# A change to a kernel

A Trainium2 kernel in Tile for eight cores. Each change is traced through the code before it is run; then its result is given, and at the end why.

## The inputs

From the reference program:

~~~python
kernel_name = 'mk_adj_resnorm_d1_adj_r2_9a4d7a'
_drawn_inputs = setup_float32
def setup_float32(seed: int=0):
    np.random.seed(seed)
    _w = jnp.asarray
    def _rec_inputs():
        import jax
        import jax.numpy as jnp
        _gk = jax.random.key(0)
        x = -0.0005207 + 1.001 * jax.random.normal(jax.random.fold_in(_gk, 1), (8, 1024, 64), jnp.float32)
        _a = jax.random.bernoulli(jax.random.fold_in(_gk, 2), 0.0078125, (1024, 1024))
        _a = jnp.logical_or(_a, jnp.swapaxes(_a, -1, -2))
        _a = jnp.logical_or(_a, jnp.eye(1024, dtype=bool))
        _af = _a.astype(jnp.float32)
        _af = _af * jax.random.uniform(jax.random.fold_in(_gk, 3), (1024, 1024), jnp.float32, 0.05, 1)
        adj = _af
        return (x, adj)
    x, adj = _rec_inputs()
    def _L0_gnn_setup():
        import jax, jax.numpy as jnp
        import numpy as np
        B, N, C_IN, C_OUT = (16, 1024, 64, 64)
        key = jax.random.key(0)
        ks = jax.random.split(key, 7)
        scale = 1.0 / np.sqrt(C_IN)
        return {'x': jax.random.normal(ks[0], (B, N, C_IN), dtype=jnp.float32), 'adj': jax.random.uniform(ks[1], (N, N), dtype=jnp.float32), 'Wq': jax.random.normal(ks[2], (C_OUT, C_IN), dtype=jnp.float32) * scale, 'bq': jax.random.normal(ks[3], (C_OUT,), dtype=jnp.float32) * scale, 'Wk': jax.random.normal(ks[4], (C_OUT, C_IN), dtype=jnp.float32) * scale, 'bk': jax.random.normal(ks[5], (C_OUT,), dtype=jnp.float32) * scale, 'Wv': jax.random.normal(ks[6], (C_OUT, C_IN), dtype=jnp.float32) * scale}
    _L0_gnn_all = _L0_gnn_setup()
    _L0_gnn_in = {k: v for k, v in _L0_gnn_all.items() if k in ('Wq', 'bq', 'Wk', 'bk', 'Wv')}
    del _L0_gnn_all
    return {'x': x, 'adj': adj, 'L0_gnn_Wq': _L0_gnn_in['Wq'], 'L0_gnn_bq': _L0_gnn_in['bq'], 'L0_gnn_Wk': _L0_gnn_in['Wk'], 'L0_gnn_bk': _L0_gnn_in['bk'], 'L0_gnn_Wv': _L0_gnn_in['Wv']}
def setup_float32(seed=0):
    import zlib
    import numpy as np
    out = dict(_drawn_inputs(seed))
    spreads = {}
    factors = {}
    for name, (base, spread) in spreads.items():
        noise = np.random.default_rng([zlib.crc32(name.encode()), seed]).standard_normal(out[name].shape)
        drawn = base * np.exp(spread * noise) if base else spread * noise
        out[name] = jnp.asarray(drawn.astype(out[name].dtype))
    for name, factor in factors.items():
        out[name] = (out[name] * factor).astype(out[name].dtype)
    return out
def setup_inputs():
    return {k: jnp.asarray(v).astype(jnp.bfloat16) for k, v in setup_float32(0).items()}
~~~

## The kernel

This version passes the check below.

~~~python
from concourse import bass, mybir
from concourse.replica_groups import get_dma_mask_from_physical, logical_to_physical_core_id
from concourse.libnrt import PhysicalAddress
BF = mybir.dt.bfloat16
F32 = mybir.dt.float32
ALU = mybir.AluOpType
ACT = mybir.ActivationFunctionType
AX = mybir.AxisListType
ENG = mybir.EngineType
def input_shard_spec():
    return {}
def route_to_rank0(arm):
    dst = logical_to_physical_core_id(arm.logical - arm.logical % 8)
    return PhysicalAddress.from_phys(dst), get_dma_mask_from_physical(arm.pa.phys, dst)
def batch_of(rank):
    return rank & 1 | (rank & 2) << 1 | (rank & 4) >> 1
def kernel(tc, ins, outs):
    nc = tc.nc
    LIMIT = 1e30
    VECTOR_SUMS = (0, 1)
    out = outs[0]
    x, adj = ins["x"], ins["adj"]
    wq_d, wk_d, wv_d, bk_d = (ins["L0_gnn_" + n] for n in ("Wq", "Wk", "Wv", "bk"))
    groups = [list(range(8))]
    with (
        tc.sbuf_pool(name="sb", bufs=1) as sb,
        tc.psum_pool(name="ps_s", bufs=3) as ps_s,
        tc.psum_pool(name="ps_m", bufs=2) as ps_m,
    ):
        xb = sb.tile([128, 8, 64], BF, name="xb")
        adjr = sb.tile([128, 1024], BF, name="adjr")
        X = sb.tile([128, 8, 8, 64], BF, name="X")
        w = sb.tile([128, 3, 64], BF, name="w")
        bk = sb.tile([128, 1], BF, name="bk")
        nc.scalar.dma_start(out=w[0:64, 1], in_=wq_d[:, :])
        adj_v = adj.rearrange("(p r) k -> r p k", r=8)
        for arm in tc.SwitchCoreId([ENG.SP], n=128):
            rank = arm.logical % 8
            nc.sync.dma_start(out=xb[:], in_=x[batch_of(rank)].rearrange("(p t) c -> p t c", t=8))
            nc.sync.dma_start(out=w[0:64, 0], in_=wk_d[:, :])
            nc.sync.dma_start(out=bk[0:64], in_=bk_d[:].unsqueeze(1))
            nc.sync.dma_start(out=adjr[:], in_=adj_v[rank])
        for i in (0, 2, 1, 3):
            b = batch_of(2 * i)
            nc.sync.dma_start(out=X[:, 2 * i:2 * i + 2], in_=x.rearrange("b (p t) c -> p b t c", t=8)[:, b:b + 2])
        ident = sb.tile([128, 128], BF, name="ident")
        nc.gpsimd.memset(ident[:], 0.0)
        nc.gpsimd.affine_select(out=ident[:], in_=ident[:], compare_op=ALU.not_equal, fill=1.0,
                                base=0, pattern=[[-1, 128]], channel_multiplier=1)
        cen = sb.tile([64, 64], BF, name="cen")
        nc.gpsimd.memset(cen[:], -1.0 / 64)
        nc.gpsimd.affine_select(out=cen[:], in_=cen[:], compare_op=ALU.not_equal, fill=63.0 / 64,
                                base=0, pattern=[[-1, 64]], channel_multiplier=1)
        cen2 = sb.tile([128, 128], BF, name="cen2")
        nc.gpsimd.memset(cen2[:], 0.0)
        nc.gpsimd.memset(cen2[0:64, 0:64], -1.0 / 64)
        nc.gpsimd.memset(cen2[64:128, 64:128], -1.0 / 64)
        nc.gpsimd.affine_select(out=cen2[:], in_=cen2[:], compare_op=ALU.not_equal, fill=63.0 / 64,
                                base=0, pattern=[[-1, 128]], channel_multiplier=1)
        sq = [sb.tile([128, 4, 65], F32, name=f"sq{h}") for h in range(2)]
        for h in range(2):
            nc.gpsimd.memset(sq[h][:, :, 64], 1e-5)
        nc.gpsimd.dma_start(out=w[0:64, 2], in_=wv_d[:, :])
        wvc = sb.tile([128, 128], BF, name="wvc")
        nc.gpsimd.memset(wvc[:], 0.0)
        warm = sb.tile([128, 512], BF, name="warm")
        ones = sb.tile([128, 128], BF, name="ones")
        nc.gpsimd.memset(ones[:], 1.0)
        M = sb.tile([128, 128], BF, name="M")
        gb = sb.tile([128, 1], F32, name="gb")
        xT = sb.tile([128, 512], BF, name="xT")
        gT = sb.tile([128, 1024], BF, name="gT")
        aT = sb.tile([128, 8, 128], BF, name="aT")
        tsend = sb.tile([128, 8, 64], BF, name="tsend")
        tT = sb.tile([128, 2, 128], BF, name="tT")
        td = sb.tile([128, 4, 64], BF, name="td")
        eps = sb.tile([128, 1], F32, name="eps")
        nc.gpsimd.memset(eps[:], 1e-5)
        tlast = sb.tile([128, 64], F32, name="tlast")
        trecv = sb.tile([128, 8, 64], BF, name="trecv")
        P = sb.tile([128, 8, 1024], BF, name="P")
        nmax = sb.tile([128, 8], F32, name="nmax")
        rsum = sb.tile([128, 8], F32, name="rsum")
        rinv = sb.tile([128, 8], F32, name="rinv")
        ts = sb.tile([128, 8, 64], BF, name="ts")
        copy = sb.tile([128, 1024], BF, name="copy")
        junk = sb.tile([128, 1024], BF, name="junk")
        S = {}
        def scores(r):
            if r not in S:
                S[r] = ps_s.tile([128, 1024], F32, tag="S", name="S")
            at = 128 * (0, 1, 4, 5, 2, 3, 6, 7)[r]
            for h in range(2):
                rows = slice(64 * h, 64 * h + 64)
                nc.tensor.matmul(S[r][:, 512 * h:512 * h + 512], lhsT=gT[rows, at:at + 128], rhs=xT[rows, :],
                                 start=True, stop=True)
        def rowmax(r):
            nc.vector.tensor_reduce(nmax[:, r:r + 1], S[r][:, 0:128], axis=AX.X, op=ALU.max, negate=True)
        def exps(r):
            nc.scalar.activation(P[:, r], S[r][:], ACT.Exp, bias=nmax[:, r:r + 1],
                                 accum_out=None if r in VECTOR_SUMS else rsum[:, r:r + 1])
        def rowsum(r):
            nc.vector.tensor_scalar(out=junk[:], in0=P[:, r], scalar1=1.0, scalar2=0.0, op0=ALU.mult, op1=ALU.add,
                                    accum_out=rsum[:, r:r + 1])
        def scale(eng, r):
            eng.tensor_scalar(out=ts[:, r], in0=trecv[:, r], scalar1=rinv[:, r:r + 1], scalar2=None, op0=ALU.mult)
        def norm(eng, r0, r1):
            nc.vector.reciprocal(rinv[:, r0:r1], rsum[:, r0:r1])
            for r in range(r0, r1):
                scale(eng, r)
        def pv(r, last=3, lhs=ts, rhs=None):
            for h in range(2):
                nc.tensor.matmul(U[64 * h:64 * h + 64, :], lhsT=lhs[:, r], rhs=(P[:, r] if rhs is None else rhs)[:, 512 * h:512 * h + 512],
                                 start=r == 0, stop=r == last)
        with tc.manual_schedule(engines={ENG.PE, ENG.Activation, ENG.DVE}):
            nc.scalar.preload_act_table_set("natural_log_exp_and_others")
            nc.vector.memset(warm[:], 0.0)
            pz = ps_m.tile([128, 512], F32, tag="m", name="pz")
            def fill(dst, n, cols=512):
                for _ in range(n):
                    nc.tensor.matmul(dst[:, 0:cols], lhsT=warm[:, 0:128], rhs=warm[:, 0:cols], start=True, stop=True)
            fill(pz[:], 4)
            fill(pz[:], 1, 256)
            px = [ps_s.tile([128, 2, 512], BF, tag="S", name=f"px{i}") for i in range(2)]
            def transpose_x(i):
                for t in range(4):
                    half = slice(64 * (t // 2), 64 * (t // 2) + 64)
                    nc.tensor.transpose(px[i][half, 0, 128 * (t % 2):128 * (t % 2) + 128], xb[:, 4 * i + t], ident[:])
                nc.vector.tensor_copy(out=xT[:, 256 * i:256 * i + 256], in_=px[i][:, 0, 0:256])
            transpose_x(0)
            pm = ps_s.tile([128, 2, 512], F32, tag="S", name="pm")
            for h in range(2):
                half = slice(64 * h, 64 * h + 64)
                nc.tensor.matmul(pm[half, 0, 0:64], lhsT=w[0:64, 0], rhs=w[0:64, 1], start=True, stop=True)
            nc.scalar.copy(M[:].rearrange("p (a b) -> p a b", a=2), pm[:, 0, 0:64].unsqueeze(1).broadcast_to([128, 2, 64]))
            transpose_x(1)
            for h in range(2):
                half = slice(64 * h, 64 * h + 64)
                nc.tensor.matmul(pm[half, 1, 0:1], lhsT=w[0:64, 1], rhs=bk[0:64], start=True, stop=True)
            nc.scalar.copy(gb[:], pm[:, 1, 0:1])
            pg0 = ps_m.tile([128, 512], F32, tag="m", name="pg0")
            nc.tensor.matmul(pg0[:, 0:128], lhsT=M[0:64, :], rhs=xT[0:64, 0:128], start=True, stop=True)
            nc.vector.tensor_scalar(out=gT[:, 0:128], in0=pg0[:, 0:128], scalar1=gb[:], scalar2=None, op0=ALU.add)
            pg = [ps_s.tile([128, 512], F32, tag="S", name=f"pg{i + 1}") for i in range(2)]
            nc.tensor.matmul(pg[0][:, 0:384], lhsT=M[0:64, :], rhs=xT[0:64, 128:512], start=True, stop=True)
            nc.tensor.matmul(pg[1][:], lhsT=M[64:128, :], rhs=xT[64:128, :], start=True, stop=True)
            nc.vector.tensor_scalar(out=gT[:, 128:512], in0=pg[0][:, 0:384], scalar1=gb[:], scalar2=None, op0=ALU.add)
            nc.scalar.activation(gT[:, 512:1024], pg[1][:], ACT.Identity, bias=gb[:])
            nc.tensor.matmul(pg0[:, 128:256], lhsT=gT[0:64, 0:128], rhs=xT[0:64, 0:128], start=True, stop=True)
            nc.vector.tensor_reduce(nmax[:, 0:1], pg0[:, 128:256], axis=AX.X, op=ALU.max, negate=True)
            scores(0)
            ad = adjr[:].rearrange("p (q t) -> p t q", t=8)
            pa = []
            def transpose_adj(i):
                pa.append(ps_m.tile([128, 4, 128], BF, tag="m", name=f"pa{i}"))
                for t in range(4):
                    nc.tensor.transpose(pa[i][:, t], ad[:, 4 * i + t], ident[:])
            exps(0)
            scores(1)
            rowmax(1)
            scores(2)
            exps(1)
            transpose_adj(0)
            rowmax(2)
            rowsum(0)
            nc.vector.tensor_copy(out=aT[:, 0:4], in_=pa[0][:])
            transpose_adj(1)
            nc.vector.tensor_copy(out=aT[:, 4:8], in_=pa[1][:])
            pt = [ps_m.tile([128, 512], F32, tag="m", name=f"pt{i}") for i in range(2)]
            part = [slice(0, 6), slice(6, 8)]
            def tmat(i):
                for t in range(8):
                    nc.tensor.matmul(pt[i][:, 0:64 * (part[i].stop - part[i].start)], lhsT=aT[:, t], rhs=X[:, part[i], t, :],
                                     start=t == 0, stop=t == 7)
            def evacuate_t(i):
                nc.vector.tensor_copy(out=tsend[:, part[i]].rearrange("p r f -> p (r f)"),
                                      in_=pt[i][:, 0:64 * (part[i].stop - part[i].start)])
            scores(3)
            rowmax(3)
            exps(2)
            scores(4)
            rowsum(1)
            rowmax(4)
            exps(3)
            tmat(0)
            nc.vector.reciprocal(rinv[:, 0:1], rsum[:, 0:1])
            nc.vector.tensor_scalar(out=copy[:], in0=P[:, 0], scalar1=rinv[:, 0:1], scalar2=None, op0=ALU.mult)
            evacuate_t(0)
            scores(5)
            rowmax(5)
            tmat(1)
            evacuate_t(1)
            with tc.collective(replica_groups=groups, shared_outs=[trecv[:]], sems=1) as cc:
                inc = cc.remote_dma_broadcast_einops(trecv[:], tsend[:], remote_sem=cc.sems[0],
                                                     rearrange="R P S F -> S P R F")
                cc.wait_inc(cc.sems[0], inc, acquire=[trecv[:]])
            pw = ps_m.tile([128, 512], F32, tag="m", name="pw")
            for h in range(2):
                half = slice(64 * h, 64 * h + 64)
                nc.tensor.matmul(pw[half, 0:64], lhsT=w[0:64, 2], rhs=cen[:], start=True, stop=True)
            scores(6)
            rowmax(6)
            exps(4)
            tt = ps_m.tile([128, 1024], BF, tag="m", name="tt")
            U = ps_m.tile([128, 512], F32, tag="m", name="U")
            tp = ps_m.tile([128, 4, 64], F32, tag="m", name="tp")
            halves = [slice(0, 64), slice(64, 128)]
            def residual(h):
                for c in range(2):
                    at = 128 * (2 * h + c)
                    for half in halves:
                        nc.tensor.matmul(po[h][half, c], lhsT=xT[:, at + half.start:at + half.stop], rhs=cen2[:],
                                         start=c == 0, stop=False, skip_group_check=True)
            nc.vector.reciprocal(rinv[:, 1:4], rsum[:, 1:4])
            nc.vector.reciprocal(rinv[:, 4:5], rsum[:, 4:5])
            exps(5)
            scores(7)
            rowmax(7)
            exps(6)
            po = [ps_s.tile([128, 2, 2, 64], F32, tag="S", name=f"po{h}") for h in range(2)]
            for h in range(2):
                half = slice(64 * h, 64 * h + 64)
                nc.vector.tensor_copy(out=wvc[half, half], in_=pw[half, 0:64])
            pv(0, lhs=trecv, rhs=copy)
            for j in range(2):
                for i in range(2):
                    nc.tensor.transpose(tt[halves[i], 128 * j:128 * j + 128], trecv[:, 4 + 2 * j + i], ident[:])
            scale(nc.vector, 1)
            scale(nc.gpsimd, 2)
            scale(nc.vector, 3)
            nc.vector.tensor_copy(out=tT[:].rearrange("p j m -> p (j m)"), in_=tt[:, 0:256])
            pv(1)
            pv(2)
            for j in range(2):
                for half in halves:
                    nc.tensor.matmul(tp[half, 2 * j:2 * j + 2].rearrange("p r f -> p (r f)"), lhsT=tT[:, j, half], rhs=wvc[:], start=True, stop=True)
            pv(3)
            residual(0)
            residual(1)
            exps(7)
            def direct(r, h):
                for c in range(2):
                    for l in range(2):
                        n = 512 * l + 128 * (2 * h + c)
                        nc.tensor.matmul(po[h][:, c, l], lhsT=P[:, r, n:n + 128], rhs=td[:, r - 4], start=False, stop=False, skip_group_check=True)
            def project(h):
                for c in range(2):
                    nc.tensor.matmul(po[h][:, c].rearrange("p l f -> p (l f)"), lhsT=uT[h][:, 128 * c:128 * c + 128], rhs=wvc[:],
                                     start=False, stop=False, skip_group_check=True)
            nc.vector.reciprocal(rinv[:, 5:7], rsum[:, 5:7])
            uT = [sb.tile([128, 256], BF, name=f"uT{h}") for h in range(2)]
            nc.vector.tensor_tensor(out=td[:, 0:3], in0=tp[:, 0:3], in1=rinv[:, 4:7].unsqueeze(2).broadcast_to([128, 3, 64]), op=ALU.mult)
            for r in range(4, 7):
                direct(r, 0)
            for h in range(2):
                nc.scalar.copy(uT[h][:], U[:, 256 * h:256 * h + 256])
            nc.vector.tensor_copy(out=tlast[:], in_=tp[:, 3])
            project(0)
            fine = sb.tile([128, 8], BF, name="fine")
            count = sb.tile([1, 1], mybir.dt.int32, name="count")
            safe = ps_s.tile([128, 1024], F32, tag="S", name="safe")
            nc.vector.reciprocal(rinv[:, 7:8], rsum[:, 7:8])
            nc.vector.tensor_scalar(out=fine[:], in0=rsum[:], scalar1=LIMIT, scalar2=None, op0=ALU.is_le)
            nc.vector.tensor_scalar(out=td[:, 3], in0=tlast[:], scalar1=rinv[:, 7:8], scalar2=None, op0=ALU.mult)
            direct(7, 0)
            nc.tensor.matmul(safe[:, 0:8], lhsT=ones[:], rhs=fine[:], start=True, stop=True)
            nc.vector.tensor_reduce(count[:], safe[0:1, 0:8], axis=AX.X, op=ALU.min)
            for r in range(4, 7):
                direct(r, 1)
            project(1)
            direct(7, 1)
            every = sb.tile([128, 2, 8, 256], BF, name="every")
            yo = [sb.tile([128, 256], BF, name=f"yo{h}") for h in range(2)]
            var = [sb.tile([128, 4], F32, name=f"var{h}") for h in range(2)]
            lnv = [sb.tile([128, 4], F32, name=f"lnv{h}") for h in range(2)]
            rstd = [sb.tile([128, 4], F32, name=f"rstd{h}") for h in range(2)]
            ov = out.rearrange("b (p h t) c -> h p b (t c)", h=2, t=4)
            with tc.collective(replica_groups=groups, shared_outs=[every[:]], sems=4) as cc:
                def squares(h):
                    return po[h][:].rearrange("p c l f -> p (c l) f")
                def variance(h):
                    nc.scalar.activation(sq[h][:, :, 0:64], squares(h), ACT.Square, scale=0.125)
                    nc.vector.tensor_reduce(var[h][:], sq[h][:], axis=AX.X, op=ALU.add)
                variance(0)
                variance(1)
                ok = nc.values_load(count[:], engines=[ENG.PE, ENG.Activation, ENG.DVE])
                with tc.If(ok < 128):
                    for r in range(8):
                        S[r] = safe
                        scores(r)
                        nc.vector.tensor_reduce(nmax[:, r:r + 1], safe[:], axis=AX.X, op=ALU.max, negate=True)
                        exps(r)
                        if r in VECTOR_SUMS:
                            rowsum(r)
                        norm(nc.vector, r, r + 1)
                        pv(r, last=7)
                    for h in range(2):
                        nc.scalar.copy(uT[h][:], U[:, 256 * h:256 * h + 256])
                        residual(h)
                        project(h)
                        for t in range(4):
                            nc.scalar.activation(sq[h][:, t, 0:64], squares(h)[:, t], ACT.Square, scale=0.125, accum_out=var[h][:, t:t + 1])
                        nc.scalar.activation(var[h][:], var[h][:], ACT.Identity, bias=eps[:])
                for h in range(2):
                    nc.scalar.activation(lnv[h][:], var[h][:], ACT.Ln)
                    nc.scalar.activation(rstd[h][:], lnv[h][:], ACT.Exp, scale=-0.5)
                    nc.vector.tensor_tensor(out=yo[h][:].rearrange("p (l c f) -> p c l f", l=2, c=2), in0=po[h][:],
                                            in1=rstd[h][:].rearrange("p (c l) -> p c l", c=2).unsqueeze(3).broadcast_to([128, 2, 2, 64]), op=ALU.mult)
                for arm in tc.SwitchCoreId([ENG.Pool, ENG.SP], n=128):
                    rank = arm.logical % 8
                    if not rank:
                        cc.wait_entry_barrier(synchronizes=[every[:]])
                    if rank:
                        pa0, mask = route_to_rank0(arm)
                        b = batch_of(rank)
                        for h in range(2):
                            cc.remote_dma(every[:, h, b], yo[h][:], remote_sem=cc.sems[b // 4 * 2 + h],
                                          pid=pa0.pnc, routing_id=pa0.rid, dma_engine_mask=mask)
                    else:
                        for h in range(2):
                            nc.sync.dma_start(out=ov[h][:, 0], in_=yo[h][:])
                        for k in range(2):
                            n_inc = 0
                            for s in range(1, 8):
                                if batch_of(s) // 4 == k:
                                    a = logical_to_physical_core_id(arm.logical + s)
                                    n_inc += get_dma_mask_from_physical(a, arm.pa.phys).bit_count()
                            slots = slice(4 * k + (k == 0), 4 * k + 4)
                            for h in range(2):
                                cc.wait_inc(cc.sems[2 * k + h], n_inc, acquire=[every[:, h, slots]])
                                nc.sync.dma_start(out=ov[h][:, slots], in_=every[:, h, slots])
~~~

## The check

Each version is built for the chip and then run in the instruction-level simulator with its race detector on. The run must end, and the outputs must be finite and agree with the reference within bounds. A version can fail by a data race, a semaphore race, a deadlock, NaN or inf, wrong values, a read of memory that it has not written, or a refusal by the build. The simulator fills memory that was never written with NaN and refuses most reads of bytes that still belong to an earlier tile. Tile gives a tile its slot at its first write; tiles of one tag take their slots in the order in which the code first writes them, while other ready work may be reordered; a deadlock over slots is found when the kernel is built.

## Change 1, to the kernel above

~~~diff
--- before.py
+++ after.py
@@ -76,6 +76,9 @@
         td = sb.tile([128, 4, 64], BF, name="td")
         eps = sb.tile([128, 1], F32, name="eps")
         nc.gpsimd.memset(eps[:], 1e-5)
+        shift = sb.tile([128, 1024], F32, name="shift")
+        euler = sb.tile([128, 1], F32, name="euler")
+        nc.gpsimd.memset(euler[:], 2.718281828)
         tlast = sb.tile([128, 64], F32, name="tlast")
         trecv = sb.tile([128, 8, 64], BF, name="trecv")
         P = sb.tile([128, 8, 1024], BF, name="P")
@@ -255,6 +258,7 @@
             for h in range(2):
                 nc.scalar.copy(uT[h][:], U[:, 256 * h:256 * h + 256])
             nc.vector.tensor_copy(out=tlast[:], in_=tp[:, 3])
+            direct(4, 1)
             project(0)
             fine = sb.tile([128, 8], BF, name="fine")
             count = sb.tile([1, 1], mybir.dt.int32, name="count")
@@ -265,7 +269,7 @@
             direct(7, 0)
             nc.tensor.matmul(safe[:, 0:8], lhsT=ones[:], rhs=fine[:], start=True, stop=True)
             nc.vector.tensor_reduce(count[:], safe[0:1, 0:8], axis=AX.X, op=ALU.min)
-            for r in range(4, 7):
+            for r in range(5, 7):
                 direct(r, 1)
             project(1)
             direct(7, 1)
@@ -278,32 +282,35 @@
             with tc.collective(replica_groups=groups, shared_outs=[every[:]], sems=4) as cc:
                 def squares(h):
                     return po[h][:].rearrange("p c l f -> p (c l) f")
-                def variance(h):
-                    nc.scalar.activation(sq[h][:, :, 0:64], squares(h), ACT.Square, scale=0.125)
+                for h in range(2):
+                    nc.scalar.activation(sq[h][:, :, 0:64], po[h][:].rearrange("p c l f -> p (c l) f"), ACT.Square, scale=0.125)
                     nc.vector.tensor_reduce(var[h][:], sq[h][:], axis=AX.X, op=ALU.add)
-                variance(0)
-                variance(1)
-                ok = nc.values_load(count[:], engines=[ENG.PE, ENG.Activation, ENG.DVE])
+                for h in range(2):
+                    nc.scalar.activation(lnv[h][:], var[h][:], ACT.Ln)
+                    nc.scalar.activation(rstd[h][:], lnv[h][:], ACT.Exp, scale=-0.5)
+                ok = nc.values_load(count[:], engines=[ENG.PE, ENG.Pool, ENG.DVE])
                 with tc.If(ok < 128):
                     for r in range(8):
                         S[r] = safe
                         scores(r)
                         nc.vector.tensor_reduce(nmax[:, r:r + 1], safe[:], axis=AX.X, op=ALU.max, negate=True)
-                        exps(r)
-                        if r in VECTOR_SUMS:
-                            rowsum(r)
+                        nc.vector.tensor_scalar(out=shift[:], in0=safe[:], scalar1=nmax[:, r:r + 1], scalar2=None, op0=ALU.add)
+                        nc.gpsimd.tensor_tensor(out=P[:, r], in0=euler[:].broadcast_to([128, 1024]), in1=shift[:], op=ALU.pow)
+                        rowsum(r)
                         norm(nc.vector, r, r + 1)
                         pv(r, last=7)
                     for h in range(2):
-                        nc.scalar.copy(uT[h][:], U[:, 256 * h:256 * h + 256])
+                        nc.vector.tensor_copy(out=uT[h][:], in_=U[:, 256 * h:256 * h + 256])
                         residual(h)
                         project(h)
-                        for t in range(4):
-                            nc.scalar.activation(sq[h][:, t, 0:64], squares(h)[:, t], ACT.Square, scale=0.125, accum_out=var[h][:, t:t + 1])
-                        nc.scalar.activation(var[h][:], var[h][:], ACT.Identity, bias=eps[:])
+                        flat = shift[:, 512 * h:512 * h + 256]
+                        square = shift[:, 512 * h + 256:512 * h + 512]
+                        nc.vector.tensor_copy(out=flat, in_=po[h][:].rearrange("p c l f -> p (c l f)"))
+                        nc.vector.tensor_tensor(out=square, in0=flat, in1=flat, op=ALU.mult)
+                        nc.vector.tensor_reduce(var[h][:], square.rearrange("p (g f) -> p g f", g=4), axis=AX.X, op=ALU.add)
+                        nc.vector.tensor_scalar(out=var[h][:], in0=var[h][:], scalar1=1.0 / 64, scalar2=1e-5, op0=ALU.mult, op1=ALU.add)
+                        nc.gpsimd.tensor_scalar(out=rstd[h][:], in0=var[h][:], scalar1=-0.5, scalar2=None, op0=ALU.pow)
                 for h in range(2):
-                    nc.scalar.activation(lnv[h][:], var[h][:], ACT.Ln)
-                    nc.scalar.activation(rstd[h][:], lnv[h][:], ACT.Exp, scale=-0.5)
                     nc.vector.tensor_tensor(out=yo[h][:].rearrange("p (l c f) -> p c l f", l=2, c=2), in0=po[h][:],
                                             in1=rstd[h][:].rearrange("p (c l) -> p c l", c=2).unsqueeze(3).broadcast_to([128, 2, 2, 64]), op=ALU.mult)
                 for arm in tc.SwitchCoreId([ENG.Pool, ENG.SP], n=128):
~~~

### Trace

1. The hunks in order.
- Hunk 1 adds `shift` [128,1024] F32 (4096 bytes per partition), `euler` [128,1] F32, and a Pool memset of `euler`.
- Hunk 2 adds `direct(4, 1)` before `project(0)`: matmuls into `po[1]` reading `P[:, 4]` and `td[:, 0]`.
- Hunk 3 shortens the later loop to `range(5, 7)`.
- Hunk 4 inlines `variance`, moves Ln/Exp on `var`, `lnv`, `rstd` ahead of the `If`, changes `values_load` engines from Activation to Pool, and rewrites the recovery branch with Pool `pow` and DVE copies. The Ln/Exp after the `If` are gone.

2. Space. SBUF per partition in the old kernel: xb 1024, adjr 2048, X 8192, P 16384, copy and junk 4096, gT 2048, aT 2048, xT 1024, every 8192, sq 2080, and small tiles of a few KiB more. That is near 60 KiB, and 4 KiB more stays far under the 208 KiB usable. Closed.

3. Does `direct(4, 1)` run in the right accumulation state? `po[1]` is [128,2,2,64] F32, 1024 bytes, in a single bank of its slot. `residual(1)` issues `start=c == 0` over both partition halves, before `exps(7)`. At c=0 each half's matmul clears bits over its two quadrants of the bank and overwrites columns 0..127; at c=1 bits for columns 128..255 are clear, so they overwrite. `direct(4,1)` follows with start=False and adds. PE starts and completes matmuls in program order. `td[:, 0]` is written by the DVE `tensor_tensor` to `td[:, 0:3]` before `direct(4, 0)` in the text, so the writer precedes. `P[:, 4]` was written by `exps(4)`.

4. Is each contribution to `po[1]` counted once? r=4 in the new place, r=5 and 6 in `range(5, 7)`, then `project(1)` and `direct(7, 1)`. For `po[0]`: `range(4, 7)`, `project(0)`, `direct(7, 0)`. Four directs each, as before. Only fp32 addition order differs.

5. Can the new PE position create a cycle in manual order? PE at `direct(4, 1)` needs `td[:, 0]` and `P[:, 4]`, both already needed by `direct(4, 0)`. Nothing on DVE or ACT earlier waits for a later PE item. Closed.

6. Main path of the norm. `sq[h][:, :, 64]` holds 1e-5; Square with scale 0.125 gives x²/64; DVE sums 65 columns into `var`. ACT then runs Ln, then Exp with -0.5, giving var^-0.5. The DVE reduce of h=0 overlaps the ACT Square of h=1 on separate `sq` tiles. ACT order is Square 0, Square 1, Ln 0, Exp 0, Ln 1, Exp 1; DVE order is reduce 0, reduce 1. No cycle. `lnv`, `rstd` and `var` are created before use.

7. Engines in the `If`. `values_load` lists PE, Pool, DVE. Instructions inside: `scores` PE; `tensor_reduce`, `tensor_scalar` DVE; `nc.gpsimd.tensor_tensor` Pool; `rowsum` DVE; `norm(nc.vector, ...)` reciprocal and scale DVE; `pv` PE; `tensor_copy`, `nc.vector.tensor_tensor` DVE; `residual`, `project` PE; final `nc.gpsimd.tensor_scalar` Pool. No ACT remains, so the list covers every engine used. Pool is not in the `manual_schedule` engines, but the old kernel already had `scale(nc.gpsimd, 2)` inside it. Pool also executes the later `SwitchCoreId`, and its program reaches the `If` first through dependencies on `count`, written by DVE earlier. No later Pool item is needed by `count`.

8. Are the Pool operands legal? `P[:, r]` SBUF BF, `euler` SBUF, `shift` SBUF; `var` and `rstd` SBUF. None is PSUM, and the Trainium skill's PSUM page bars Pool only from PSUM operands. That is why `shift` is first written by DVE from `safe`. The broadcast `euler[:].broadcast_to([128, 1024])` has step 0 in the free dim, an ordinary element step. Whether `pow` is accepted for Pool tensor_tensor the Trainium skill does not say; `ALU.pow` is an elementwise ALU operation and the printed lines give no contrary rule.

9. DVE inputs. `tensor_scalar` reads `safe` (PSUM) with a pointer scalar in SBUF: one PSUM tensor. The square of `flat` reads SBUF twice with the same start partition 0, so no mismatch of quadrants. `flat` is F32 columns 512h..512h+255, `square` 512h+256..512h+511; for h=1 that ends at 1024. The shapes match: `po[h]` flattened is 256; `flat` is 256; `square` as g=4, f=64 reduces to [128,4]. The order (c l) matches `var`'s use in `rstd` rearranged "p (c l)". The mean and eps: sum/64 + 1e-5, the same quantity as step 6.

10. Does the branch give right exponents? `nmax` is the negated max, `shift` = s − max ≤ 0, e^shift lies in (0, 1]. `rowsum` runs for every r now, since no Exp activation with an accumulator output is left in the branch. `rsum` ≥ about 1, finite. Whether the branch is taken on these inputs: `fine` is 1 where rsum ≤ 1e30, and `count` is the min over r of a sum over 128 partitions, 128 when all are fine. The shift uses the max over the first 128 columns only, so passing the 1e30 limit needs a gap near 69. With x of unit scale and weights scaled 1/8, scores have spread about 8 and exceptional rows perhaps 30, so the gap usually stays below it. The branch is then skipped.

11. If skipped, are all tiles still written and ordered? `rstd` is written by ACT before the `If` and rewritten by Pool inside it, a WAW across engines. ACT's Exp also reads `var`-derived `lnv`, and DVE rewrites `var` inside. Tile tracks those accesses through tile history and emits the semaphores. After the `If`, DVE's `yo` multiply waits on `rstd` from ACT and, where taken, Pool. `uT` is rewritten by DVE after `project` reads; likewise tracked.

12. A second writer to PSUM: ACT reads `po[h]` for Square before the `If`, then in the branch PE `residual(h)` restarts `po[h]`. The tracked WAR orders it. ACT no longer appears in the branch, but its Square must still be complete before PE's `residual(h)` there. Closed the same way.

13. Collective tail. `yo[h]` is sent by `remote_dma` and `dma_start` as before; semaphore counts, slots and `every` are unaltered. Pool is in the tail's arms and now also branches, but it passes the `If` on every core independently, and cores that skip or take it still send both halves once.

14. Weighing. The riskiest new access is the post-`If` read of `rstd[h]`, now written by ACT before the branch and possibly by Pool within; `nc.scalar.activation(rstd[h][:], lnv[h][:], ACT.Exp, scale=-0.5)` writes it unconditionally. A residual risk is the builder's acceptance of Pool `pow` with a broadcast operand. The forecast is that the version passes.

Verdict before the run: it passes the check (chance of passing: 77 in 100).

### Result

The version was refused by the build.

~~~text
AssertionError: tensor_scalar on nc.gpsimd: op0=pow and op1=bypass must each be one of bypass, add, subtract, mult, max, min, is_equal, is_gt, is_ge, is_le, is_lt, the Pool engine's TENSOR_SCALAR op set (neuron-cc: NCC_IXCG966 "Instruction engine check failed (Pool)"; a bit-vector op pair is a Vector-engine-only form there, NCC_IBIR766). not_equal and the bit-vector ops run on nc.vector.tensor_scalar; divide, pow, mod and abs_max on neither engine's tensor_scalar
~~~

## Trying a fix

The message refuses a `tensor_scalar` on `nc.gpsimd` with `op0=pow` and `op1=bypass`; `pow` is in neither engine's `tensor_scalar` set. Only the recovery branch's last line, `nc.gpsimd.tensor_scalar(out=rstd[h][:], in0=var[h][:], scalar1=-0.5, scalar2=None, op0=ALU.pow)`, has that form; change 1 added it. The other Pool `tensor_scalar`, in `scale(nc.gpsimd, 2)`, uses `mult`, which is listed. The Pool `tensor_tensor` with `ALU.pow` stands earlier in the branch and its builder call likely went through. A repair that keeps the Scalar engine out of the branch and Ln and Exp ahead of the `If`, as the change does, must supply var^-0.5 there in another form, and moving to `nc.vector.tensor_scalar` would be refused too. The same `tensor_tensor` form serves, with the exponent -0.5 in a [128, 1] tile broadcast over four columns.

~~~diff
--- before.py
+++ after.py
@@ -80,4 +80,6 @@
         euler = sb.tile([128, 1], F32, name="euler")
         nc.gpsimd.memset(euler[:], 2.718281828)
+        power = sb.tile([128, 1], F32, name="power")
+        nc.gpsimd.memset(power[:], -0.5)
         tlast = sb.tile([128, 64], F32, name="tlast")
         trecv = sb.tile([128, 8, 64], BF, name="trecv")
@@ -310,5 +312,5 @@
                         nc.vector.tensor_reduce(var[h][:], square.rearrange("p (g f) -> p g f", g=4), axis=AX.X, op=ALU.add)
                         nc.vector.tensor_scalar(out=var[h][:], in0=var[h][:], scalar1=1.0 / 64, scalar2=1e-5, op0=ALU.mult, op1=ALU.add)
-                        nc.gpsimd.tensor_scalar(out=rstd[h][:], in0=var[h][:], scalar1=-0.5, scalar2=None, op0=ALU.pow)
+                        nc.gpsimd.tensor_tensor(out=rstd[h][:], in0=var[h][:], in1=power[:].broadcast_to([128, 4]), op=ALU.pow)
                 for h in range(2):
                     nc.vector.tensor_tensor(out=yo[h][:].rearrange("p (l c f) -> p c l f", l=2, c=2), in0=po[h][:],
~~~

No Pool `tensor_scalar` with `pow` is left, and all operands of the new instruction are F32 in SBUF with four columns per partition. `power` adds one small tile and is written once, before the branch. The base `var[h]` is at least 1e-5, so the power is finite. What remains is a later refusal of the Pool `tensor_tensor` power, now used twice, or a fault in the branch that this assertion hid. The version most likely passes. Chance of passing: 85 in 100.

The patched version passed the check.

The run confirms that both Pool `tensor_tensor` powers pass the build, which the try had only called likely for the one in `euler`; the patched version was not run on a chip. The patch cures the fault for the check: the same power is taken by an accepted form, at the price of a small tile and a memset, and no part of the change is given up. Whether the check takes the branch is not shown, so its values are not proven.

## Why change 1 failed

The rule comes from the message: an operation is permitted per instruction form and engine, and it is checked as the kernel is built, so it does not matter whether the branch is ever taken. Before the change, `rstd` came from Ln and Exp activations after the `If`, and the one `tensor_scalar` on Pool only multiplied.

On a chip. The build refuses this version, so no program exists and nothing reaches a chip.

The trace in hindsight. Step 8 went wrong. It listed `var` and `rstd` as SBUF operands and asked about `pow` only for "Pool tensor_tensor", the form that was accepted. The refused form was named in step 7 only for its engine and never checked for its operation. Step 8 then closed on "the printed lines give no contrary rule", which is an absence and not a check; step 14 carried the doubt over to the broadcast operand of the wrong line. The printed diff showed two Pool instruction forms using `pow`, each needing its own check; the exact permitted set is in the message.

Step 4 ends on a false sentence: the fp32 addition order does not differ, since `po[1]` still receives `residual(1)`, then r=4, 5 and 6, then `project(1)`, then r=7, and the order for `po[0]` is untouched; only the place of `direct(4, 1)` among the other tiles' matmuls moved. Step 10 is also loose: "exceptional rows perhaps 30" has no derivation. Step 7's remark that Pool reaches the `If` "first through dependencies on `count`" does not show an order among Pool's instructions.

To carry over. When a change moves arithmetic to Pool, check each pair of instruction form and ALU operation separately: here `pow` was accepted in `tensor_tensor` and refused in `tensor_scalar`, although both lines stand inside the same conditional block.
